# A change to a kernel

A Trainium2 kernel in raw Bass. Each change is traced through the code before it is run; then its result is given, and at the end why.

## The inputs

From the reference program:

~~~python
kernel_name = 'mk_gnn_preln_d4_gnn_r16_37f8c3'
~~~

The reference program's inputs, by name, type and shape:

~~~text
x: float32 [3125, 64]
src: int32 [103125]
dst: int32 [103125]
edge_attr_32: float32 [103125, 32]
edge_attr_64: float32 [103125, 64]
edge_weight: float32 [103125]
edge_weight_n2: float32 [103125]
L0_gnn_W: float32 [64, 64]
L0_gnn_b: float32 [64]
L0_gnn_deg_coeff: float32 [2]
L0_gnn_coeff_param: float32 [3]
L0_gnn_scale_param: float32 [1]
L1_gnn_We: float32 [32, 64]
L1_gnn_be: float32 [64]
L1_gnn_W1: float32 [64, 64]
L1_gnn_b1: float32 [64]
L1_gnn_W2: float32 [64, 64]
L1_gnn_b2: float32 [64]
L1_gnn_eps_gin: float32 []
L1_gnn_gamma: float32 [64]
L1_gnn_beta: float32 [64]
L2_gnn_node_ln_w: float32 [64]
L2_gnn_node_ln_b: float32 [64]
L2_gnn_node_W: float32 [32, 64]
L2_gnn_node_b: float32 [32]
L2_gnn_edge_ln_w: float32 [64]
L2_gnn_edge_ln_b: float32 [64]
L2_gnn_edge_W: float32 [32, 64]
L2_gnn_edge_b: float32 [32]
L2_gnn_red_ln_w: float32 [64]
L2_gnn_red_ln_b: float32 [64]
L2_gnn_red_W: float32 [64, 64]
L2_gnn_red_b: float32 [64]
L3_gnn_W_l: float32 [64, 384]
L3_gnn_W_r: float32 [64, 384]
L3_gnn_att: float32 [6, 64]
L3_gnn_bias: float32 [64]
~~~

## The kernel

This version passes the check below. Parts that the changes do not touch are left out, as marked.

~~~python
import numpy as np
from contextlib import ExitStack, contextmanager
import concourse.bass as bass
from concourse import mybir
F32 = mybir.dt.float32
I32 = mybir.dt.int32
F16 = mybir.dt.float16
BF16 = mybir.dt.bfloat16
ALU = mybir.AluOpType
ACT = mybir.ActivationFunctionType
AX = mybir.AxisListType.X
DVE = mybir.EngineType.DVE
SP = mybir.EngineType.SP
P = 128
N = 3125
E = 103125
D = 64
B = 8
ROWS = B * P
BATCHES = -(-E // (2 * ROWS)) * 2
# ... lines 21 to 26 stand in the diff
NR = -(-N // 64) * 64
MID = NR // 2
LIFT = 4096.0
EXPONENT = 0x7F800000
LEAST = 0x00800000
H = 6
HP = H // 2
HALF = D // 2
WH = D + 1
ZH = D + 2
# ... lines 37 to 39 left out
EARLY_PAIRS = (35, 47)
EARLY_ROWS = 112
class Ctx:
# ... lines 43 to 46 left out
    def sb(self, name, shape, dtype=F32):
        return self.stack.enter_context(self.nc.sbuf_tensor(self.phase + name, shape, dtype))
    def ps(self, name, shape, dtype=F32):
        return self.stack.enter_context(self.nc.psum_tensor(self.phase + name, shape, dtype))
    def sem(self, name):
        self.used.append(self.nc.alloc_semaphore(self.phase + name))
        return self.used[-1]
    def sems(self, *names):
        return [self.sem(n) for n in names]
# ... lines 56 to 65 left out
class Chain:
    def __init__(self, engine, sem):
        self.engine, self.sem, self.count = engine, sem, 0
    def __call__(self, ins):
        self.count += 1
        ins.then_inc(self.sem, 1)
        self.engine.wait_ge(self.sem, self.count)
def pairs(engine, body):
    body(0, False)
    with engine.Fori(1, PAIRS - 1) as t:
        body(t, False)
    body(PAIRS - 1, True)
def by_parity(engine, body):
    for t in (0, 1, 2):
        body(t, t % 2, t // 2)
    with engine.Fori(1, PAIRS // 2 - 1) as u:
        body(2 * u + 1, 1, u)
# ... lines 83 to 88 stand in the diff
    return not empty(not more(t, 1), h)
def behind_one(t, q, m, h):
    return (t, 1, q, m) if h == 0 else (t + 1, 0, 1 - q, m + q)
# ... lines 92 to 102 left out
def wait_past(engine, sem, value):
    if not isinstance(value, int) or value > 0:
        engine.wait_ge(sem, value)
def over(ap, n):
    return ap.unsqueeze(2).to_broadcast([ap.shape[0], ap.shape[1], n])
# ... lines 108 to 111 left out
def setup(nc, k, ins):
    with Ctx(nc, "setup_") as c:
# ... lines 114 to 123 stand in the diff
        za, zb, zc = c.sb("za", [P, TILES]), c.sb("zb", [P, TILES]), c.sb("zc", [P, TILES])
        small = c.sb("small", [P, 16])
        Wlr, tmp = c.sb("Wlr", [P, H * D]), c.sb("tmp", [P, H * D])
        Watt = c.sb("Watt", [P, H])
# ... lines 128 to 137 stand in the diff
            (k.elw[:, :], ins["elw"]), (k.elb[:, :], ins["elb"]), (k.eW[:, :], ins["eWT"]),
            (k.rlw[:, :], ins["rlw"]), (k.rlb[:, :], ins["rlb"]),
# ... lines 140 to 142 left out
        for j in range(HP):
# ... lines 144 to 160 stand in the diff
                step = Chain(pool, pool_s)
# ... lines 162 to 171 stand in the diff
                act.activation(zb[:, :], za[:, :], ACT.Abs).then_inc(act_s, 1)
                act.activation(small[:, 1:2], small[:, 0:1], ACT.Abs).then_inc(act_s, 1)
                act.wait_ge(act_s, 2)
                act.activation(zc[:, :], zb[:, :], ACT.Exp, scale=-1.0).then_inc(act_s, 1)
                act.activation(small[:, 2:3], small[:, 1:2], ACT.Exp, scale=-1.0).then_inc(act_s, 1)
                act.activation(k.coeff_e[:, :], k.coeff_d[:, :], ACT.Exp).then_inc(act_s, 1)
                act.wait_ge(act_s, 5)
                act.activation(zb[:, :], zc[:, :], ACT.Ln, bias=1.0).then_inc(soft_ready, 1)
                act.activation(small[:, 3:4], small[:, 2:3], ACT.Ln, bias=1.0).then_inc(soft_ready, 1)
# ... lines 181 to 186 stand in the diff
                dve.memset(k.nothing[:, :], 0.0)
# ... lines 188 to 196 stand in the diff
                step(dve.tensor_scalar(k.win_node[:, :], zc[:, :], k.col0[:, :], None, ALU.add))
                step(dve.tensor_tensor(k.ident[:, :], k.row0[:, :],
# ... lines 199 to 282 left out
    def dve(self, dve, step, out, in_, tmp, relu=False):
# ... lines 284 to 302 left out
        last = pe.transpose(ps[0:D, b * P:(b + 1) * P], src[:, b, :], k.ident[:, :])
# ... lines 304 to 311 left out
        ps = c.ps("node_ps", [P, 4096])
# ... lines 313 to 345 left out
        agg = c.ps("sums_ps", [P, 2048])
# ... lines 347 to 371 left out
def node2(nc, k, ga):
    with Ctx(nc, "node2_") as c:
        (step_s, hT_ready, gin_ready, ones_ready, m1_ready, r_ready, m2_ready, copied, leaky, h_ready, zT_ready,
         zTs_ready, n_ready, hn_ready, lT_ready, lTs_ready, e_ready, stored, cleared) = c.sems(
# ... lines 376 to 379 left out
        ps = c.ps("node_ps", [P, 4096])
        chunks = [range(b, min(NB, b + 4)) for b in range(0, NB, 4)]
        banks = [range(b, min(NB, b + 8)) for b in range(0, NB, 8)]
        parts = [range(0, 12), range(12, NB)]
        def cols(blocks):
# ... lines 385 to 390 stand in the diff
            def _(pe):
                def turn(src, width, blocks, ready):
# ... lines 393 to 395 left out
                def apply(weights, depth, width, blocks):
                    for b in blocks:
                        last = pe.matmul(ps[:, b * D:b * D + width], k.hT[0:depth, b * P:(b + 1) * P], weights,
                                         start=True, stop=True)
# ... lines 400 to 407 stand in the diff
                    if g % 2 or g == len(chunks) - 1:
# ... lines 409 to 418 left out
                for blocks in chunks:
                    pe.wait_ge(h_ready, 1 if blocks[-1] in parts[0] else 2)
# ... lines 421 to 434 left out
            def _(pool):
                nc.gpsimd.memset(k.hT[D:D + 1, :], 1.0).then_inc(ones_ready, 1)
# ... lines 437 to 443 stand in the diff
                nc.gpsimd.memset(k.acc[1], 0.0).then_inc(cleared, 1)
                pool.wait_ge(cleared, 2)
# ... lines 446 to 449 left out
            def _(act):
                def relu(g):
                    act.wait_ge(m1_ready, g + 1)
                    act.activation(k.hT[0:D, cols(chunks[g])], ps[0:D, cols(chunks[g])], ACT.Relu,
                                   bias=k.b1[:, :]).then_inc(r_ready, 1)
                def copy(i):
                    act.wait_ge(m2_ready, i + 1)
                    act.activation(k.t1[:, rows(banks[i]), :], m2[:, rows(banks[i]), :], ACT.Copy).then_inc(copied, 1)
# ... lines 458 to 466 left out
                for g, blocks in enumerate(chunks):
                    act.wait_ge(zT_ready, g + 1)
                    act.activation(k.hT[0:D, cols(blocks)], ps[0:D, cols(blocks)], ACT.Copy).then_inc(zTs_ready, 1)
                norm.act(act)
                for g, blocks in enumerate(chunks):
                    act.wait_ge(lT_ready, g + 1)
                    act.activation(k.hT[0:HALF, cols(blocks)], ps[0:HALF, cols(blocks)], ACT.Copy).then_inc(lTs_ready, 1)
                norm.act(act)
            @block.vector
            def _(dve):
# ... lines 477 to 490 stand in the diff
                    dve.wait_ge(copied, i + 1)
# ... lines 492 to 536 left out
def node3(nc, k):
    with Ctx(nc, "node3_") as c:
# ... lines 539 to 541 left out
        ps = c.ps("node_ps", [P, 8, 512])
        PER = 7
# ... lines 544 to 579 left out
        step_s, one_summed, two_summed, oT_ready, copied, o_ready, m_ready, e_ready, x_ready, stored = c.sems(
            "dve_step", "summed_by_gpsimd", "summed_by_vector", "heads_t_in_psum", "heads_t_ready", "heads_in_psum", "negative_part_ready", "exp_ready", "x_ready", "out_stored")
        ps = c.ps("node_ps", [P, 4096])
        half = NPAD // 1024 * 512
# ... lines 584 to 639 left out
        self.idx = [c.sb(f"gather_idx{b}", [P, B], I32) for b in range(4)]
        self.gate = c.sem("pool_gate")
        self.idx_loaded = [c.sem(f"idx_loaded{b}") for b in range(4)]
        self.gathered = [c.sem(f"gathered{b}") for b in range(4)]
    def load(self, sp, t, h, q, m):
        b = 2 * q + h
        wait_past(sp, self.gathered[b], B * 16 * m)
        sp.dma_start(self.idx[b][:, :], self.k.src_t[:, bass.ds(t * 2 * B + h * B, B)]
                     ).then_inc(self.idx_loaded[b], 16)
# ... lines 649 to 665 left out
    def loop(self, nc, pool, kept=None, begun=False):
        def body(t, q, m):
            if begun and isinstance(t, int) and t == 0:
                return
            for h in (0, 1):
                if used_batch(t, h):
                    self.gather(nc, pool, t, h, q, m, kept)
        by_parity(pool, body)
# ... lines 674 to 676 left out
        skip_runtime_bounds_check_because="dst is a node's number, 0 to N - 1, or N in the padding")[1]
def onehot(dve, k, out, t, h, row):
    a = row.shape[1]
    own = k.dst_rel[:, bass.ds(t * 2 * B + h * B, B)].unsqueeze(2).unsqueeze(3)
    return dve.tensor_tensor(out.rearrange("p b (a w) -> p b a w", a=a), own.to_broadcast([P, B, a, P // a]),
                             row.unsqueeze(1).to_broadcast([P, B, a, P // a]), ALU.is_equal)
# ... lines 683 to 690 left out
        idx = [c.sb(f"gather_idx{q}", [P, PB], I32) for q in (0, 1)]
# ... lines 692 to 696 left out
        col = [c.sb(f"src_col{q}", [P, PB]) for q in (0, 1)]
# ... lines 698 to 707 left out
        acc = c.ps("sums_ps", [P, 7, 512])
        idx_loaded = [c.sem(f"idx_loaded{q}") for q in (0, 1)]
        gathered = [c.sem(f"gathered{q}") for q in (0, 1)]
# ... lines 711 to 722 left out
        gate = c.sem("pool_gate")
# ... lines 724 to 748 left out
                def body(t, q, m):
                    pool.wait_ge(idx_loaded[q], 16 * (m + 1))
                    wait_past(pool, prod_done, t - 1)
                    wait_past(pool, norms_done, t - 1)
                    pool.sem_inc(gate, 1)
                    for j in range(tiles_of(t)):
                        nc.gpsimd.indirect_dma_start(
                            g[q][:, j, :], None, k.t_wh[:, :],
                            bass.IndirectOffsetOnAxis(ap=idx[q][:, j:j + 1], axis=0)).then_inc(gathered[q], 16)
# ... lines 758 to 786 left out
                def body(t, q, m):
                    pe.wait_ge(lo_ready, t + 1)
                    for j in range(tiles_of(t)):
                        add_up(t, q, j)
                        if j in (1, 5, 9) and more(t, 2):
                            expand(t + 2, q, m + 1, j // 4)
# ... lines 793 to 799 left out
                def rows(t, q, part):
                    a, b = PARTS[part]
                    act.wait_ge(wc_ready, 3 * t + part + 1)
                    wait_past(act, v_done, t - 1)
                    act.activation(wcs[q][:, a:b, :], parts_of(b - a), ACT.Copy).then_inc(wc_read, 1)
# ... lines 805 to 819 left out
                def body(t, q, m):
                    for a in (1, 2, 3):
                        if more(t, 2):
                            rows(t + 2, q, a - 1)
                        if BY_ACT[a] < tiles_of(t):
                            one(t, q, a)
                    if more(t, 1):
                        one(t + 1, 1 - q, 0)
# ... lines 828 to 978 left out
def accumulate(nc, dve, k, ps, rows, t, h, n, added):
    for j, base in enumerate(window_starts(nc, k, DVE, t, h)):
        dve.wait_ge(added[j - 2], n if j != 1 else n + 1)
        acc = k.acc[j % 2][0:rows, bass.ds(base, P)]
        dve.tensor_tensor(acc, acc, ps[0:rows, j, :], ALU.add).then_inc(added[j], 1)
def run_marks(dve, k, ids, src, loop, turn, counts_t, carry_t, carry, ps, step, loaded, ready, turned, carry_ready, carried):
# ... lines 985 to 999 left out
    for i, (before, behind) in enumerate([(k.before, k.behind), (k.kept_before, k.kept_behind)]):
# ... lines 1001 to 1011 left out
    step(dve.tensor_scalar(k.times[:, :], k.times[:, :], 1.0, None, ALU.is_equal))
# ... lines 1013 to 1032 stand in the diff
        loop = c.sb("loop", [P, TILES])
        turn = c.sb("marks", [P, 3, SIDES2])
        counts_t = c.sb("counts_t", [1, P])
        carry_t = c.sb("counts_carry_t", [1, P])
        carry = c.sb("counts_carry", [P, 1])
# ... lines 1038 to 1077 stand in the diff
                mm.then_inc(marks_turned, 1)
# ... lines 1079 to 1140 stand in the diff
        oh = [c.sb(f"onehot{h}", [P, B, P]) for h in (0, 1)]
        msg = [c.sb(f"msg{h}", [P, B, D + 1]) for h in (0, 1)]
# ... lines 1143 to 1151 left out
        sums = c.ps("sums_ps", [D + 1, B, P])
        ea_ready = [c.sem(f"edge_attr_loaded{b}") for b in range(4)]
        (hep_ready, sq1, std1_ready, inv1, he_sc, he_b, cat_ready, catT_ready, rp_ready,
         sq2, std2_ready, inv2, u_sc, u_b, oh_ready, msg_ready, sums_ready, ones_ready) = c.sems(
# ... lines 1156 to 1159 left out
        added = [c.sem(f"added{j}") for j in range(B)]
        row_ready = c.sem("columns_in_psum")
        fixed = c.ps("constants_ps", [P, 512])
        row, ec, rc = fixed[:, 0:P].unsqueeze(1), fixed[:, P:P + HALF], fixed[:, 2 * P:2 * P + D]
        with nc.Block() as block:
            @block.sync
            def _(sp):
                for h in (0, 1):
                    ga.load(sp, 1, h, 1, 0)
                def body(t, q, m):
                    for h in (0, 1):
                        if not used_batch(t, h):
                            continue
                        if used_batch(t, h + 1) and not (isinstance(t, int) and 2 * t + h + 1 < 4):
                            tt, hh, qq, mm = behind_one(t, q, m, h)
                            ga.load(sp, tt, hh, qq, mm)
                        b = 2 * q + h
                        wait_past(sp, hep_ready, 2 * t + h - 3)
                        sp.dma_start(ea[b][:, :, :].rearrange("p i e -> p (i e)"), k.ea64[bass.ds(2 * t + h, 1)].rearrange("a f e -> (a f) e")
                                     ).then_inc(ea_ready[b], 16)
# ... lines 1180 to 1296 left out
                def add(n, h, t):
                    dve.wait_ge(sums_ready, n)
                    accumulate(nc, dve, k, sums, D + 1, t, h, n, added)
# ... lines 1300 to 1340 left out
        ga = Gather(c, k, k.t_h3, lambda b, j: g[b][:, j, :], hcTp_ready)
# ... lines 1342 to 1344 left out
                def load(t, h):
                    n = 2 * t + h + 1
                    sp.wait_ge(hcTp_ready, n)
                    sp.wait_ge(oht_ready, n)
                    sp.dma_start(drow[h][:, :], k.dst_row[bass.ds(2 * t + h, 1), :].to_broadcast([P, ROWS])
                                 ).then_inc(rows_ready[h], 16)
                    for j, base in enumerate(window_starts(nc, k, SP, t, h)):
                        sp.dma_start(win[h][:, j, :], k.t_h3[bass.ds(base, P), :]
                                     ).then_inc(win_ready[h], 16)
# ... lines 1354 to 1463 left out
                def body(t, first, last):
                    for h in (0, 1):
                        if empty(last, h):
                            continue
                        n = 2 * t + h + 1
                        if not empty(last, h + 1):
                            turned(n + 1, 1 - h)
                        if not (first and h == 0):
                            store(n - 1, 1 - h, 2 * t + h - 1, t - 1 + h)
# ... lines 1473 to 1531 left out
    GROUPS = (range(0, HP), range(HP, H))
# ... lines 1533 to 1542 left out
        loaded, cleared, ahead, back, ends_ready, ends_turned, endsT_ready, carryT_ready, carry_turned, carry_ready = c.sems(
            "scores_loaded", "tables_cleared", "scanned_ahead", "scanned_back", "ends_ready", "ends_t_in_psum",
            "ends_t_ready", "carry_t_ready", "carry_in_psum", "carry_ready")
        from_before, from_behind, m_ready, p_ready, counted, total_ready, log_ready, inverted, a_ready, stored = c.sems(
            "joined_before", "joined_behind", "shifted_ready", "exp_ready", "counted", "total_ready", "log_ready",
            "inverse_ready", "alpha_ready", "alpha_stored")
# ... lines 1549 to 1680 left out
def edge3b(nc, k):
    POOL_T, ACT_T = range(0, 5), range(5, 8)
    with Ctx(nc, "edge3b_") as c:
# ... lines 1684 to 1687 left out
        oh = [c.sb(f"onehot{h}", [P, B, P]) for h in (0, 1)]
        alp = [c.ps(f"alpha_ps{h}", [P, H * B]) for h in (0, 1)]
        sums = [c.ps(f"sums_ps{i}", [P, HP, P]) for i in range(4)]
        row = c.ps("columns_ps", [P, 1, P])
# ... lines 1692 to 1694 left out
        alp_ready, al_ready, hp_pool, hp_act, oh_ready, zeroed = c.sems(
            "alpha_in_psum", "alpha_ready", "weighted_by_gpsimd",
            "weighted_by_scalar", "onehot_ready", "accumulator_zeroed")
        summed = [c.sem(f"sums_in_psum{j}") for j in range(B)]
        added = [c.sem(f"added{j}") for j in range(B)]
# ... lines 1700 to 1705 left out
        with nc.Block() as block:
# ... lines 1707 to 1725 left out
                def body(t, last):
                    for h in (0, 1):
                        if empty(last, h):
                            continue
                        n = 2 * t + h + 1
                        pool.wait_ge(st_ready[h], 16 * (t + 1))
                        pool.wait_ge(summed[B - 1], n)
                        pool.wait_ge(al_ready, n)
                        weigh(nc.gpsimd, h, POOL_T).then_inc(hp_pool, 1)
# ... lines 1735 to 1782 left out
            def _(dve):
# ... lines 1784 to 1798 left out
                def body(t, last):
                    for h in (0, 1):
# ... lines 1801 to 1805 left out
                        for j, base in enumerate(window_starts(nc, k, DVE, t, h)):
                            dve.wait_ge(summed[j], n + 2 if j == B - 1 else n)
                            dve.wait_ge(added[j - 2], n + starts[j - 2] - (j < 2))
                            acc = acc3[j % 2][:, :, bass.ds(base, P)]
                            dve.tensor_tensor(acc, acc, sums[j % 4][:, :, :], ALU.add).then_inc(added[j], 1)
                pairs(dve, body)
def build(nc, ins, out):
    k = Kept()
    dram = lambda name, shape: nc.dram_tensor(name, shape, F32).ap()
    k.t_wh = dram("table_wh", (NPAD, WH))
    k.t_h = dram("table_h", (NPAD, D))
# ... lines 1817 to 1822 stand in the diff
        ins["src_t"], ins["dst_row"], ins["ea32"], ins["ea64"], ins["dst_seq"])
    with Ctx(nc) as c:
# ... lines 1825 to 1830 left out
        k.dst_i = c.sb("dst_i", [P, TILES], I32)
        k.src_f = c.sb("src_f", [P, TILES])
        k.dst_rel = c.sb("dst_rel", [P, TILES])
        k.win_node = c.sb("win_node", [P, TILES])
        k.w_pos = c.sb("w_pos", [P, TILES])
        k.w_neg = c.sb("w_neg", [P, TILES])
        k.ident = c.sb("ident", [P, P])
# ... lines 1838 to 1843 stand in the diff
        k.W0 = c.sb("W0", [D + 1, D])
        widths = [2, 3, 1, 1, D, HALF, D, D, D, D, H * D]
        k.vectors = c.sb("vectors", [P, sum(widths)])
        (k.deg_coeff, k.coeff, k.scale, k.eps_gin, k.be, k.eb, k.gamma, k.beta, k.rb, k.bias3, k.att_row) = (
            k.vectors[:, sum(widths[:i]):sum(widths[:i + 1])] for i in range(len(widths)))
        k.coeff_d = c.sb("coeff_d", [P, 3])
# ... lines 1850 to 1857 stand in the diff
        k.nlw = c.sb("nlw", [D, 1])
# ... lines 1859 to 1887 left out
            node1(nc, k)
# ... lines 1889 to 1894 stand in the diff
            k.before, k.behind, k.kept_before, k.kept_behind, k.times = (
                layers.sb(name, [P, TILES]) for name in (
# ... lines 1897 to 1899 left out
            with Ctx(nc, "table2_") as shared:
                cat = [shared.sb(f"cat{b}", [P, B // 2, 2, D]) for b in range(4)]
                turned = shared.sem("cat_t_in_psum")
                ga = Gather(shared, k, k.t_hn, lambda b, j: cat[b][:, j % 4, j // 4, 0:HALF], turned)
# ... lines 1904 to 1912 left out
def kernel(x, src, dst, edge_attr_32, edge_attr_64, edge_weight, edge_weight_n2, L0_gnn_W, L0_gnn_b,
# ... lines 1914 to 1920 left out
    def padded(a, rows, fill=0):
# ... lines 1922 to 1925 left out
    def by_tile(a, fill=0):
        return np.ascontiguousarray(padded(a, TILES * P, fill).reshape(TILES, P).T)
# ... lines 1928 to 1933 stand in the diff
    def row(a):
# ... lines 1935 to 1937 left out
    def col(a):
        return np.ascontiguousarray(np.asarray(a).reshape(-1, 1))
# ... lines 1940 to 1942 left out
    arrays = {
        "x": padded(x, NPAD),
        "src_t": by_tile(src), "dst_t": by_tile(dst, N),
# ... lines 1946 to 1954 stand in the diff
        "elw": col(L2_gnn_edge_ln_w), "elb": col(L2_gnn_edge_ln_b),
# ... lines 1956 to 1965 left out
    ins = {name[3:]: nc.dram_tensor(name, a.shape, mybir.dt.from_np(a.dtype), kind="ExternalInput").ap()
# ... lines 1967 to 1970 left out
~~~

## The check

Each version is built for the chip and then run in the instruction-level simulator with its race detector on. The run must end, and the outputs must be finite and agree with the reference within bounds. A version can fail by a data race, a semaphore race, a deadlock, NaN or inf, wrong values, a read of memory that it has not written, or a refusal by the build. The simulator fills memory that was never written with NaN and refuses most reads of bytes that still belong to an earlier tile.

## Change 1, to the kernel above

~~~diff
--- before.py
+++ after.py
@@ -21,6 +21,8 @@
 TILES = BATCHES * B
 PAIRS = BATCHES // 2
 USED = -(-E // ROWS)
+GROUP = 4
+GROUPS = -(-USED // (2 * GROUP)) * 2
 NB = -(-(N + P) // P)
 NPAD = NB * P
 PB = 2 * B
@@ -83,6 +85,17 @@
         body(2 * u + 2, 0, u + 1)
     for t in (PAIRS - 2, PAIRS - 1):
         body(t, t % 2, t // 2)
+def by_groups(engine, body):
+    body(0)
+    with engine.Fori(1, GROUPS // 2 - 1) as u:
+        body(u)
+    body(GROUPS // 2 - 1)
+def live(n):
+    return not isinstance(n, int) or n < USED
+def batch_starts(nc, k, engine, n):
+    return nc.values_load_multi_w_load_instructions(
+        k.dst_i[0:1, bass.ds(n * B, B)], [engine], min_val=0, max_val=N,
+        skip_runtime_bounds_check_because="dst is a node's number, 0 to N - 1, or N in the padding")[1]
 def empty(last, h):
     return last and h >= USED - (BATCHES - 2)
 def used_batch(t, h):
@@ -114,10 +127,13 @@
         loaded, chain_s, pool_s, act_s, z_ready, soft_ready, done, x_loaded = c.sems(
             "params_loaded", "dve_step", "pool_step", "act_step",
             "softplus_arg_ready", "softplus_parts_ready", "fold_in_psum", "x_loaded")
-        zero_ready, zero_stored = c.sems("zeros_ready", "zeros_stored")
+        zero_ready, zero_stored, run_ready, run_stored, blocks_ready = c.sems(
+            "zeros_ready", "zeros_stored", "src_numbers_ready", "src_numbers_stored", "blocks_cleared")
         zeros = c.sb("zeros", [H * B, P])
         w2 = c.sb("deg_v", [P, TILES])
         norm = Norm(c, k)
+        run_i = c.sb("src_run_i", [P, TILES], I32)
+        run_h = c.sb("src_run_h", [P, TILES], F16)
         w1 = c.sb("adj_v", [P, TILES])
         dst_f = c.sb("dst_f", [P, TILES])
         base_i = c.sb("base_i", [P, TILES], I32)
@@ -128,10 +144,11 @@
         loads = [
             (k.vectors[:, :], ins["vectors"].partition_broadcast(P)),
             (k.src_i[:, :], ins["src_t"]), (k.dst_i[:, :], ins["dst_t"]),
-            (w1[:, :], ins["w_t"]), (w2[:, :], ins["w2_t"]),
+            (w1[:, :], ins["w_t"]), (w2[:, :], ins["w2_t"]), (run_i[:, :], k.src_run),
             (base_i[:, :], ins["dst_t"][0:1, :].to_broadcast([P, TILES])),
             (k.W0[0:D, :], ins["W0"]), (k.W0[D:D + 1, :], ins["b0"]),
-            (k.We[:, :], ins["We"]), (k.W1[:, :], ins["W1"]), (k.b1[:, :], ins["b1"]),
+            (k.W1[0:D, :], ins["W1"]), (k.W1[D:P, :], ins["W1"]), (k.b1[:, :], ins["b1"]),
+            (k.be_col[0:D, :], ins["be"]),
             (k.W2[0:D, :], ins["W2"]), (k.W2[D:D + 1, :], ins["b2"]),
             (k.nW[0:D, :], ins["nWT"]), (k.nW[D:D + 1, :], ins["nb"]),
             (k.nlw[:, :], ins["nlw"]), (k.nlb[:, :], ins["nlb"]),
@@ -144,17 +161,25 @@
             for o in range(2):
                 loads.append((k.Wl_h[o * D:(o + 1) * D, j, :],
                               ins["Wl"][:, (2 * j + o) * D:(2 * j + o + 1) * D]))
+        blocks = [(k.We[32 * a:32 * a + 32, a * D:(a + 1) * D], ins["We"]) for a in range(4)]
         with nc.Block() as block:
             @block.sync
             def _(sp):
                 sp.dma_start(k.x[:, :, :], ins["x"].rearrange("(p b) d -> p b d", p=P)).then_inc(x_loaded, 16)
-                for dst, src in loads[8:]:
+                for dst, src in loads[9:]:
+                    sp.dma_start(dst, src).then_inc(loaded, 16)
+                sp.wait_ge(blocks_ready, 1)
+                for dst, src in blocks:
                     sp.dma_start(dst, src).then_inc(loaded, 16)
                 sp.wait_ge(zero_ready, 1)
                 for n in range(USED, BATCHES):
                     sp.dma_start(k.scores_d[:, n:n + 1].rearrange("h a b e -> h (a b) e"), zeros[:, :]
                                  ).then_inc(zero_stored, 16)
-                sp.wait_ge(loaded, 16 * len(loads))
+                sp.wait_ge(run_ready, 1)
+                sp.dma_start(k.t_src.rearrange("n e -> (n e)").rearrange("(p e) -> p e", p=P), run_h[:, :]
+                             ).then_inc(run_stored, 16)
+                sp.wait_ge(run_stored, 16)
+                sp.wait_ge(loaded, 16 * (len(loads) + len(blocks)))
                 sp.wait_ge(zero_stored, 16 * (BATCHES - USED))
             @block.gpsimd
             def _(pool):
@@ -162,10 +187,11 @@
                 exact = dict(allow_small_or_imprecise_dtypes=True)
                 pool.iota(k.row0[:, :], pattern=[[1, P]], base=0, channel_multiplier=0, **exact)
                 step(pool.iota(k.col0[:, :], pattern=[[0, 1]], base=0, channel_multiplier=1, **exact))
+                pool.iota(k.node_col[:, :], pattern=[[1, NB]], base=-MID, channel_multiplier=NB, **exact)
                 pool.iota(k.node_row[:, :], pattern=[[1, NR]], base=-MID, channel_multiplier=0, **exact)
             @block.scalar
             def _(act):
-                for dst, src in loads[:8]:
+                for dst, src in loads[:9]:
                     act.dma_start(dst, src).then_inc(loaded, 16)
                 norm.act(act)
                 act.wait_ge(z_ready, 1)
@@ -181,6 +207,8 @@
             @block.vector
             def _(dve):
                 step = Chain(dve, chain_s)
+                dve.memset(k.We[:, :], 0.0).then_inc(blocks_ready, 1)
+                dve.memset(k.be_col[D:P, :], 0.0)
                 dve.memset(zeros[:, :], 0.0).then_inc(zero_ready, 1)
                 dve.memset(k.eps[:, :], 1e-5)
                 dve.memset(k.tiny[:, :], 1e-30)
@@ -188,9 +216,11 @@
                 step(dve.memset(k.coeff_s[:, :], 0.0))
                 dve.wait_ge(x_loaded, 16)
                 norm.dve(dve, step, k.h[:, :, :], k.x[:, :, :], k.t1[:, :, :], relu=True)
-                dve.wait_ge(loaded, 16 * len(loads))
+                dve.wait_ge(loaded, 16 * (len(loads) + len(blocks)))
                 dve.wait_ge(pool_s, 1)
                 step(dve.tensor_copy(k.src_f[:, :], k.src_i[:, :]))
+                dve.tensor_scalar(run_h[:, :], run_i[:, :], float(-MID), None, ALU.add).then_inc(run_ready, 1)
+                step(dve.tensor_scalar(k.be_col[0:D, :], k.be_col[0:D, :], LIFT, None, ALU.mult))
                 step(dve.tensor_copy(dst_f[:, :], k.dst_i[:, :]))
                 step(dve.tensor_copy(zc[:, :], base_i[:, :]))
                 step(dve.tensor_tensor(k.dst_rel[:, :], dst_f[:, :], zc[:, :], ALU.subtract))
@@ -385,6 +415,7 @@
             return slice(blocks[0] * P, (blocks[-1] + 1) * P)
         def rows(blocks):
             return slice(blocks[0], blocks[-1] + 1)
+        both = k.acc_both.rearrange("p (q b) -> p b q", b=NB)
         m2 = tiles3(ps[:, 0:NB * D], NB)
         with nc.Block() as block:
             @block.tensor
@@ -400,8 +431,8 @@
                     return last
                 def first(g):
                     pe.wait_ge(gin_ready, g + 1)
-                    pe.matmul(ps[0:D, cols(chunks[g])], k.W1[:, :], k.acc[1][0:D, cols(chunks[g])],
-                              start=True, stop=True).then_inc(m1_ready, 1)
+                    pe.matmul(ps[0:D, cols(chunks[g])].rearrange("p (b q) -> p b q", q=P), k.W1[:, :],
+                              both[:, rows(chunks[g]), :], start=True, stop=True).then_inc(m1_ready, 1)
                 def second(g):
                     pe.wait_ge(r_ready, g + 1)
                     last = apply(k.W2[:, :], D + 1, D, chunks[g])
@@ -437,7 +468,7 @@
                 pool.wait_ge(ones_ready, 1)
                 nc.gpsimd.memset(k.wh[:, :, HALF:D], 0.0).then_inc(ones_ready, 1)
                 pool.wait_ge(ones_ready, 2)
-                pool.wait_ge(gin_ready, len(chunks))
+                pool.wait_ge(m1_ready, len(chunks))
                 nc.gpsimd.memset(k.acc[0], 0.0).then_inc(cleared, 1)
                 pool.wait_ge(h_ready, 2)
                 pool.wait_ge(cleared, 1)
@@ -477,14 +508,12 @@
                 step = Chain(dve, step_s)
                 s = norm.stat
                 step(dve.tensor_scalar(k.eps1[:, :], k.eps_gin[:, :], 1.0, None, ALU.add))
-                step(dve.tensor_tensor(k.acc[0][0:D, :], k.acc[0][0:D, :], k.acc[1][0:D, :], ALU.add))
-                sums = k.acc[0][0:D, :].rearrange("p (q b) -> p b q", b=NB)
                 own = ps[0:D, 0:NPAD].rearrange("p (b q) -> p b q", b=NB)
-                gin = k.acc[1][0:D, :].rearrange("p (b q) -> p b q", b=NB)
+                gin = both[0:D, :, :]
                 for g, blocks in enumerate(chunks):
                     dve.wait_ge(hT_ready, g + 1)
                     dve.scalar_tensor_tensor(gin[:, rows(blocks), :], own[:, rows(blocks), :], k.eps1[0:D, :],
-                                             sums[:, rows(blocks), :], ALU.mult, ALU.add).then_inc(gin_ready, 1)
+                                             gin[:, rows(blocks), :], ALU.mult, ALU.add).then_inc(gin_ready, 1)
                 step(dve.tensor_tensor(k.x[:, :, :], k.x[:, :, :], rows_over(k.beta[:, :], NB), ALU.add))
                 for i, bank in enumerate(banks):
                     t = k.t1[:, rows(bank), :]
@@ -1013,20 +1042,24 @@
     step(dve.tensor_tensor(k.times[:, :], k.times[:, :], loop[:, :], ALU.mult))
     step(dve.tensor_scalar(k.times[:, :], k.times[:, :], 1.0, None, ALU.add))
 def edge1(nc, k):
+    RING = 12
+    PART = [(NB * p // GROUP, NB * (p + 1) // GROUP) for p in range(GROUP)]
+    TAKEN = GROUP - 1
     with Ctx(nc, "edge1_") as c:
-        g = [c.sb(f"src_rows{b}", [P, B, D]) for b in range(4)]
-        ea = [c.sb(f"edge_attr{b}", [32, ROWS]) for b in range(4)]
+        idx = [c.sb(f"gather_idx{p}", [P, B], I32) for p in range(TAKEN)]
+        g = [c.sb(f"src_rows{p}", [P, B, D]) for p in range(TAKEN)]
+        ea = [c.sb(f"edge_attr{p}", [P, 2 * P]) for p in range(GROUP)]
         oh = [c.sb(f"onehot{h}", [P, B, P]) for h in (0, 1)]
         msg = [c.sb(f"msg{h}", [P, B, D]) for h in (0, 1)]
+        srcb = [c.sb(f"src_everywhere{v}", [P, ROWS], F16) for v in (0, 1)]
+        ring = [c.sb(f"onehot_src{r}", [P, ROWS], F16) for r in range(RING)]
+        rowsT = c.sb("src_rows_t", [P, ROWS])
+        h16 = c.sb("h_halves", [P, NB, 2 * D], F16)
+        high_ready = c.sem("high_halves_ready")
         m = [c.ps(f"msg_ps{h}", [P, B, D]) for h in (0, 1)]
-        sp_ = [c.ps(f"sums_ps{h}", [D, B, P]) for h in (0, 1)]
+        sp_ = [c.ps(f"sums_ps{h}", [P, B // 2, P]) for h in (0, 1)]
+        rowsTp = c.ps("src_rows_t_ps", [P, ROWS])
         row = c.ps("columns_ps", [P, 1, P])
-        ea_ready = [c.sem(f"edge_attr_loaded{b}") for b in range(4)]
-        oh_ready, m_ready, msg_ready, sums_ready = c.sems(
-            "onehot_ready", "msg_in_psum", "msg_ready", "sums_in_psum")
-        ga = Gather(c, k, k.t_h, lambda b, j: g[b][:, j, :], m_ready)
-        added = [c.sem(f"added{j}") for j in range(B)]
-        cleared = c.sem("accumulators_cleared")
         row_ready = c.sem("columns_in_psum")
         ids = c.sb("dst_seq", [P, TILES + 2], I32)
         src = c.sb("src_seq", [P, TILES], I32)
@@ -1038,40 +1071,98 @@
         marks = c.ps("marks_ps", [P, 512])
         marks_step, seq_loaded, marks_ready, marks_turned, count_ready, count_turned = c.sems(
             "marks_step", "sequences_loaded", "marks_ready", "marks_in_psum", "counts_carry_ready", "counts_carry_in_psum")
+        idx_loaded = [c.sem(f"idx_loaded{p}") for p in range(TAKEN)]
+        gathered = [c.sem(f"gathered{p}") for p in range(TAKEN)]
+        ea_loaded = [c.sem(f"edge_attr_loaded{p}") for p in range(GROUP)]
+        srcb_loaded = [c.sem(f"src_loaded{v}") for v in (0, 1)]
+        added = [c.sem(f"added{j}") for j in range(B)]
+        (oh_ready, m_ready, msg_ready, sums_ready, hot_ready, hot_used, rowsT_ready, prepared,
+         gate) = c.sems(
+            "onehot_ready", "msg_in_psum", "msg_ready", "sums_in_psum", "onehot_src_ready",
+            "onehot_src_used", "src_rows_t_ready", "buffers_prepared", "pool_gate")
         with nc.Block() as block:
             @block.sync
             def _(sp):
-                ga.load(sp, 0, 0, 0, 0)
-                def body(t, q, m):
-                    for h in (0, 1):
-                        if not used_batch(t, h):
-                            continue
-                        if used_batch(t, h + 1):
-                            tt, hh, qq, mm = behind_one(t, q, m, h)
-                            ga.load(sp, tt, hh, qq, mm)
-                        b = 2 * q + h
-                        wait_past(sp, m_ready, 2 * t + h - 1)
-                        sp.dma_start(ea[b][:, :], k.ea32[bass.ds(2 * t + h, 1)].rearrange("a f e -> (a f) e")
-                                     ).then_inc(ea_ready[b], 16)
-                by_parity(sp, body)
+                def numbers(gi, v):
+                    wait_past(sp, hot_ready, NB * (gi - 1))
+                    sp.dma_start(srcb[v][:, :], k.t_src[bass.ds(GROUP * gi + TAKEN, 1), :].to_broadcast([P, ROWS])
+                                 ).then_inc(srcb_loaded[v], 16)
+                def body(u):
+                    for v in (0, 1):
+                        gi = 2 * u + v
+                        for p in range(TAKEN):
+                            if not live(GROUP * gi + p):
+                                continue
+                            wait_past(sp, gathered[p], 16 * B * gi)
+                            sp.dma_start(idx[p][:, :], k.src_t[:, bass.ds((GROUP * gi + p) * B, B)]
+                                         ).then_inc(idx_loaded[p], 16)
+                        if live(GROUP * gi + GROUP + TAKEN):
+                            numbers(gi + 1, 1 - v)
+                        for p in range(GROUP):
+                            n = GROUP * gi + p
+                            if live(n):
+                                wait_past(sp, m_ready, n - TAKEN)
+                                sp.dma_start(ea[p][:, :], k.ea32[bass.ds(n, 1)].rearrange("a f e -> (a f) e")
+                                             ).then_inc(ea_loaded[p], 16)
+                numbers(0, 0)
+                by_groups(sp, body)
             @block.gpsimd
             def _(pool):
-                ga.loop(nc, pool)
+                def body(u):
+                    for v in (0, 1):
+                        gi = 2 * u + v
+                        for p in range(TAKEN):
+                            if not live(GROUP * gi + p):
+                                continue
+                            pool.wait_ge(idx_loaded[p], 16 * (gi + 1))
+                            wait_past(pool, m_ready, GROUP * gi + p - TAKEN)
+                            pool.sem_inc(gate, 1)
+                            for j in range(B):
+                                nc.gpsimd.indirect_dma_start(
+                                    g[p][:, j, :], None, k.t_h[:, :],
+                                    bass.IndirectOffsetOnAxis(ap=idx[p][:, j:j + 1], axis=0)
+                                    ).then_inc(gathered[p], 16)
+                by_groups(pool, body)
             @block.tensor
             def _(pe):
-                def messages(n, h, q, m_):
-                    b = 2 * q + h
-                    pe.wait_ge(msg_ready, n)
-                    pe.wait_ge(ea_ready[b], 16 * (m_ + 1))
-                    pe.wait_ge(ga.gathered[b], B * 16 * (m_ + 1))
-                    pe.matmul(m[h][:, :, :], k.ident[:, :], g[b][:, :, :], start=True, stop=False)
+                def select(gi, b0, b1):
+                    for b in range(b0, b1):
+                        if b == 0:
+                            wait_past(pe, rowsT_ready, gi)
+                        pe.wait_ge(hot_ready, NB * gi + b + 1)
+                        for o in (0, 512):
+                            mm = pe.matmul(rowsTp[:, o:o + 512], h16[:, b, :], ring[b % RING][:, o:o + 512],
+                                           start=(b == 0), stop=(b == NB - 1))
+                        mm.then_inc(hot_used, 1)
+                def messages(gi, v, p):
+                    n, h = GROUP * gi + p, p % 2
+                    wait_past(pe, msg_ready, n - 1)
+                    pe.wait_ge(ea_loaded[p], 16 * (gi + 1))
+                    if p < TAKEN:
+                        pe.wait_ge(gathered[p], 16 * B * (gi + 1))
+                        pe.matmul(m[h][:, :, :], k.ident[:, :], g[p][:, :, :], start=True, stop=False)
+                    else:
+                        pe.wait_ge(rowsT_ready, gi + 1)
+                        for j in range(B):
+                            pe.matmul(m[h][:, j, :], rowsT[:, j * P:(j + 1) * P], k.stacked[:, :],
+                                      start=(j == 0), stop=False)
+                    for i in (0, 1):
+                        mm = pe.matmul(m[h][:, 4 * i:4 * i + 4, :], ea[p][:, i * P:(i + 1) * P],
+                                       k.We.rearrange("p (a d) -> p a d", a=4), start=False, stop=(i == 1))
+                    mm.then_inc(m_ready, 1)
+                def sums(gi, v, p):
+                    n, h = GROUP * gi + p, p % 2
+                    pe.wait_ge(msg_ready, n + 1)
+                    pe.wait_ge(oh_ready, n + 1)
+                    wait_past(pe, added[B - 1], n - 1)
                     for j in range(B):
-                        mm = pe.matmul(m[h][:, j, :], ea[b][:, j * P:(j + 1) * P], k.We[:, :],
-                                       start=False, stop=(j == B - 1))
-                    mm.then_inc(m_ready, 1)
-                pe.sem_inc(sums_ready, 2)
-                pe.sem_inc(m_ready, 2)
-                messages(1, 0, 0, 0)
+                        mm = pe.matmul(sp_[h][j % 2 * D:(j % 2 + 1) * D, j // 2, :], msg[h][:, j, :],
+                                       oh[h][:, j, :], start=True, stop=True)
+                    mm.then_inc(sums_ready, 1)
+                pe.wait_ge(prepared, 1)
+                select(0, 0, NB)
+                messages(0, 0, 0)
+                messages(0, 0, 1)
                 pe.wait_ge(marks_ready, 1)
                 for i in range(3):
                     mm = pe.matmul(marks[0:SIDES2, i * P:(i + 1) * P], turn[:, i, :], k.ident[:, :], start=True, stop=True)
@@ -1079,62 +1170,106 @@
                 pe.wait_ge(count_ready, 1)
                 pe.matmul(marks[:, 3 * P:3 * P + 1], carry_t[:, :], k.ident[0:1, 0:1], start=True,
                           stop=True).then_inc(count_turned, 1)
-                def body(t, q, m_):
-                    for h in (0, 1):
-                        if not used_batch(t, h):
-                            continue
-                        n = 2 * t + h + 1
-                        if used_batch(t, h + 1):
-                            tt, hh, qq, mm = behind_one(t, q, m_, h)
-                            messages(n + 1, hh, qq, mm)
-                        pe.wait_ge(added[B - 1], n)
-                        pe.wait_ge(oh_ready, n)
-                        pe.wait_ge(msg_ready, n + 2)
-                        for j in range(B):
-                            mm = pe.matmul(sp_[h][:, j, :], msg[h][:, j, :], oh[h][:, j, :],
-                                           start=True, stop=True)
-                        mm.then_inc(sums_ready, 1)
-                by_parity(pe, body)
+                sums(0, 0, 0)
+                def body(u):
+                    for v in (0, 1):
+                        gi = 2 * u + v
+                        for p in range(GROUP):
+                            b0, b1 = PART[p]
+                            one = (gi, v, p + 1) if p < TAKEN else (gi + 1, 1 - v, 0)
+                            two = (gi, v, p + 2) if p + 2 < GROUP else (gi + 1, 1 - v, p + 2 - GROUP)
+                            ahead = live(GROUP * gi + GROUP + TAKEN)
+                            if ahead:
+                                select(gi + 1, b0, b0 + 2)
+                            if live(GROUP * gi + p + 1):
+                                sums(*one)
+                            if ahead:
+                                select(gi + 1, b0 + 2, b0 + 4)
+                            if live(GROUP * gi + p + 2):
+                                messages(*two)
+                            if ahead:
+                                select(gi + 1, b0 + 4, b1)
+                by_groups(pe, body)
             @block.scalar
             def _(act):
-                act.sem_inc(msg_ready, 2)
+                def relu(gi, v, p):
+                    n, h = GROUP * gi + p, p % 2
+                    act.wait_ge(m_ready, n + 1)
+                    wait_past(act, sums_ready, n - 1)
+                    act.activation(msg[h][:, :, :], m[h][:, :, :], ACT.Relu).then_inc(msg_ready, 1)
+                def take(gi):
+                    act.wait_ge(hot_used, NB * (gi + 1))
+                    wait_past(act, m_ready, GROUP * gi)
+                    act.activation(rowsT[:, :], rowsTp[:, :], ACT.Identity, bias=k.be_col[:, :]).then_inc(rowsT_ready, 1)
                 act.dma_start(ids[:, 0:TILES], k.dst_seq[0:P * TILES].rearrange("(q e) -> q e", q=P)
                               ).then_inc(seq_loaded, 16)
                 act.dma_start(ids[:, TILES:TILES + 2],
                               k.dst_seq[TILES:TILES + P * TILES].rearrange("(q e) -> q e", q=P)[:, 0:2]
                               ).then_inc(seq_loaded, 16)
                 act.dma_start(src[:, :], k.src_run[:, :]).then_inc(seq_loaded, 16)
-                def body(t, last):
-                    for h in (0, 1):
-                        if empty(last, h):
-                            continue
-                        n = 2 * t + h + 1
-                        act.wait_ge(m_ready, n + 2)
-                        act.wait_ge(sums_ready, n)
-                        act.activation(msg[h][:, :, :], m[h][:, :, :], ACT.Relu).then_inc(msg_ready, 1)
-                pairs(act, body)
+                act.activation(h16[:, :, 0:D], k.h[:, :, :], ACT.Copy, scale=LIFT).then_inc(high_ready, 1)
+                take(0)
+                relu(0, 0, 0)
+                relu(0, 0, 1)
+                def body(u):
+                    for v in (0, 1):
+                        gi = 2 * u + v
+                        for p in range(GROUP):
+                            two = (gi, v, p + 2) if p + 2 < GROUP else (gi + 1, 1 - v, p + 2 - GROUP)
+                            if live(GROUP * gi + p + 2):
+                                relu(*two)
+                        if live(GROUP * gi + GROUP + TAKEN):
+                            take(gi + 1)
+                by_groups(act, body)
             @block.vector
             def _(dve):
-                dve.sem_inc(added[B - 2], 1)
-                dve.sem_inc(added[B - 1], 2)
-                for acc in k.acc:
-                    dve.memset(acc, 0.0).then_inc(cleared, 1)
+                def hot(gi, v, u, b):
+                    if b == 0:
+                        dve.wait_ge(srcb_loaded[v], 16 * (u + 1))
+                    wait_past(dve, hot_used, NB * gi + b + 1 - RING)
+                    dve.tensor_scalar(ring[b % RING][:, :], srcb[v][:, :], k.node_col[:, b:b + 1], None,
+                                      ALU.is_equal).then_inc(hot_ready, 1)
+                def onehot_of(n, h):
+                    dve.tensor_tensor(oh[h][:, :, :], over(k.dst_rel[:, bass.ds(n * B, B)], P),
+                                      row[:, :, :].to_broadcast([P, B, P]), ALU.is_equal).then_inc(oh_ready, 1)
+                def add(n, h, j, base):
+                    if j > 1:
+                        dve.wait_ge(added[j - 2], n + 1)
+                    else:
+                        wait_past(dve, added[B - 2 + j], n)
+                    half = slice(j % 2 * D, (j % 2 + 1) * D)
+                    acc = k.acc_both[half, bass.ds(base, P)]
+                    dve.tensor_tensor(acc, acc, sp_[h][half, j // 2, :], ALU.add).then_inc(added[j], 1)
+                dve.wait_ge(high_ready, 1)
+                dve.scalar_tensor_tensor(h16[:, :, D:2 * D], k.h[:, :, :], LIFT, h16[:, :, 0:D], ALU.mult,
+                                         ALU.subtract).then_inc(prepared, 1)
+                for b in range(NB):
+                    hot(0, 0, 0, b)
                 dve.tensor_copy(row[:, 0, :], k.row0[:, :]).then_inc(row_ready, 1)
                 dve.wait_ge(row_ready, 1)
-                onehot(dve, k, oh[0][:, :, :], 0, 0, row[:, :, :]).then_inc(oh_ready, 1)
-                dve.wait_ge(cleared, 2)
+                onehot_of(0, 0)
+                onehot_of(1, 1)
+                dve.memset(k.acc_both, 0.0).then_inc(prepared, 1)
+                dve.wait_ge(prepared, 2)
                 run_marks(dve, k, ids, src, loop, turn, counts_t, carry_t, carry, marks, Chain(dve, marks_step),
                           seq_loaded, marks_ready, marks_turned, count_ready, count_turned)
-                def body(t, last):
-                    for h in (0, 1):
-                        if empty(last, h):
-                            continue
-                        n = 2 * t + h + 1
-                        if not empty(last, h + 1):
-                            onehot(dve, k, oh[1 - h][:, :, :], t + h, 1 - h, row[:, :, :]).then_inc(oh_ready, 1)
-                        dve.wait_ge(sums_ready, n + 2)
-                        accumulate(nc, dve, k, sp_[h], D, t, h, n, added)
-                pairs(dve, body)
+                def body(u):
+                    for v in (0, 1):
+                        gi = 2 * u + v
+                        for p in range(GROUP):
+                            n, h = GROUP * gi + p, p % 2
+                            b0, b1 = PART[p]
+                            ahead = live(GROUP * gi + GROUP + TAKEN)
+                            if not live(n):
+                                continue
+                            dve.wait_ge(sums_ready, n + 1)
+                            if live(n + 2):
+                                onehot_of(n + 2, h)
+                            for j, base in enumerate(batch_starts(nc, k, DVE, n)):
+                                add(n, h, j, base)
+                                if ahead and b0 + j < b1:
+                                    hot(gi + 1, 1 - v, u + v, b0 + j)
+                by_groups(dve, body)
 def edge2(nc, k, cat, ga, catTp_ready):
     with Ctx(nc, "edge2_") as c:
         ea = [c.sb(f"edge_attr{b}", [P, B // 2, P]) for b in range(4)]
@@ -1817,6 +1952,7 @@
     k.t_hn = dram("table_hn", (NPAD, HALF))
     k.t_h3 = dram("table_h3", (NPAD, D))
     k.kept = dram("kept_rows", (BATCHES, P, B * D))
+    k.t_src = nc.dram_tensor("table_src", (BATCHES, ROWS), F16).ap()
     k.scores_d = dram("scores_by_head", (H, BATCHES, B, P))
     k.src_run = ins["src_run"]
     k.src_t, k.dst_row, k.ea32, k.ea64, k.dst_seq = (
@@ -1838,6 +1974,8 @@
         k.row0 = c.sb("row0", [P, P])
         k.stacked = c.sb("stacked", [P, D])
         k.col0 = c.sb("col0", [P, 1])
+        k.node_col = c.sb("node_col", [P, NB])
+        k.be_col = c.sb("be_col", [P, 1])
         k.tiny = c.sb("tiny", [P, 1])
         k.eps = c.sb("eps", [P, 1])
         k.center = c.sb("center", [D, D])
@@ -1850,8 +1988,8 @@
         k.coeff_e = c.sb("coeff_e", [P, 3])
         k.coeff_s = c.sb("coeff_s", [P, 3])
         k.eps1 = c.sb("eps1", [P, 1])
-        k.We = c.sb("We", [32, D])
-        k.W1 = c.sb("W1", [D, D])
+        k.We = c.sb("We", [P, 4 * D])
+        k.W1 = c.sb("W1", [P, D])
         k.b1 = c.sb("b1", [D, 1])
         k.W2 = c.sb("W2", [D + 1, D])
         k.nW = c.sb("nW", [D + 1, HALF])
@@ -1889,6 +2027,7 @@
         with Ctx(nc, "layers_") as layers:
             k.accT = layers.sb("accT", [P, HP * NPAD])
             k.hT = k.accT[0:D + 1, NPAD:2 * NPAD]
+            k.acc_both = k.accT[:, 0:NPAD]
             k.acc = [k.accT[0:D + 1, 0:NPAD], k.accT[0:D + 1, 2 * NPAD:3 * NPAD]]
             k.t2 = k.accT[:, 2 * NPAD:2 * NPAD + NB * D].rearrange("p (b d) -> p b d", b=NB)
             k.starts, k.ends, k.keeps = k.src_f, k.w_pos, k.w_neg
@@ -1928,6 +2067,9 @@
     def by_half_batch_t(a):
         a = by_batch_t(a).reshape(BATCHES, a.shape[1], 2, ROWS // 2)
         return np.ascontiguousarray(a.transpose(0, 2, 1, 3).reshape(BATCHES, -1, ROWS // 2))
+    def by_four_tiles(a):
+        a = by_batch_t(a).reshape(BATCHES, a.shape[1], 2, 4, P)
+        return np.ascontiguousarray(a.transpose(0, 3, 1, 2, 4).reshape(BATCHES, 4 * a.shape[1], 2 * P))
     def by_batch_t(a):
         a = padded(a, TILES * P)
         return np.ascontiguousarray(a.reshape(BATCHES, ROWS, a.shape[1]).transpose(0, 2, 1))
@@ -1946,9 +2088,9 @@
         "src_run": padded(src, TILES * P).reshape(P, TILES),
         "dst_row": padded(dst, TILES * P, N).reshape(BATCHES, ROWS), "dst_seq": seq,
         "w_t": by_tile(edge_weight), "w2_t": by_tile(edge_weight_n2),
-        "ea32": by_batch_t(edge_attr_32), "ea64": by_half_batch_t(edge_attr_64),
+        "ea32": by_four_tiles(edge_attr_32), "ea64": by_half_batch_t(edge_attr_64),
         "W0": L0_gnn_W, "b0": row(L0_gnn_b),
-        "We": L1_gnn_We, "W1": L1_gnn_W1, "b1": col(L1_gnn_b1),
+        "We": L1_gnn_We, "be": col(L1_gnn_be), "W1": L1_gnn_W1, "b1": col(L1_gnn_b1),
         "W2": L1_gnn_W2, "b2": row(L1_gnn_b2),
         "nWT": np.asarray(L2_gnn_node_W).T, "nb": row(L2_gnn_node_b),
         "nlw": col(L2_gnn_node_ln_w), "nlb": col(L2_gnn_node_ln_b),
~~~

### Trace

1. Hunks, in order.
   - Constants and helpers: GROUP=4 and GROUPS, plus `by_groups`, `live`, `batch_starts`.
   - Setup: `run_i`, `run_h`, `blocks_ready`, `run_ready` and `run_stored`. The loads split moves from 8 to 9. `We` becomes block-diagonal and `W1` doubled; `be_col` and `node_col` are new.
   - node2: `both` over `acc_both`, one 128-deep first matmul, and the pool memset now waits on `m1_ready`.
   - edge1: rebuilt with 3 gathered batches per group and a fourth made by one-hot matmuls (`srcb`, 12-slot `ring`, `h16`, `rowsTp`, `rowsT`), and new `sp_` shapes.
   - Build and host: `t_src`, `acc_both`, `by_four_tiles`, `be`.

2. Constants. BATCHES=102, TILES=816, USED=101, GROUPS=26, NB=26, NPAD=3328, MID=1568. `by_groups` runs u=0, 1..11, 12. For u=12, gi is 24 and 25 and n=96..103, of which 96..100 are live. The largest gi in the Fori is 23, where 4*23+7=99 is live, so the always-true `live` on registers is right. Group 25 holds only batch 100 at p=0, so no selection is needed for it, and `ahead` is false at gi=24 (103).

3. Setup. Are the act loads still the same ones? vectors, src, dst, w1, w2, run_i, base, W0, b0 make nine, matching `loads[:9]`. The block DMAs wait on `blocks_ready`, incremented by the memset of `We`. `be_col[D:P]` is memset and `be_col[0:D]` is loaded, so these are disjoint. SP waits `run_ready`, which DVE gives after `loaded`; SP has issued every load before that wait, so there is no cycle. Values from -1568 to 1759 are exact in fp16. `t_src` holds 102*1024=104448=128*816 elements. Other waiters on `loaded` in the left-out lines cannot be checked.

4. PSUM in edge1. `m` takes 2 banks, `sp_` is 4*128*4=2048 bytes each so 2, `rowsTp` 2, `row` 1, `marks` 1: eight in all. SBUF growth is about 25 KB per partition; the whole total cannot be formed from the printed lines.

5. Message arithmetic. `by_four_tiles` puts tile 4i+a on partitions 32a..32a+31, columns i*P onward. `We` has block a at rows 32a, columns aD, so output columns 4i..4i+3 get their own tiles. For p=3, `start=(j==0)` clears the bank's bits and j=1..7 then overwrite their own columns, as the Trainium skill's PSUM page describes for `first_mm`; the edge-attribute matmuls add. The bias enters as be*LIFT in the high half only.

6. Buffers of the gathered path. `ea[p]` reload waits `m_ready` n-3, meaning batch n-4 is finished. Pool waits the same value for `g[p]`. `idx[p]` waits gathered 128*gi. `m[h]` waits `msg_ready` n-1, meaning batch n-2 was read. `sp_[h]` waits `added[7]` n-1; each of the two add chains is in order and `sums` n-2 is consumed. j=6 reads the even half of `sp_[h]`: is it covered by added[7]? add 6 is issued before add 7 on DVE, whose queue is FIFO, and add 6 at batch n-2 is also waited by batch n-1's add 0, though PE looks only at added[7]. DVE's next instruction after an op starts when the pipe has emptied, so add 6 is not the leading suspicion.

7. `srcb`. `numbers(gi+1, 1-v)` waits `hot_ready` 26*gi, which finishes group gi-1, the last reader of that slot. DVE waits `16*(u+v+1)` for group gi+1: v=0 gives load u+1 of slot 1, v=1 gives load u+2 of slot 0. Both agree.

8. The ring. `hot` writes `ring[b % RING]` after `wait_past(dve, hot_used, NB * gi + b + 1 - RING)`. The slot is taken from b, but the wait counts linearly through groups. Within a group slot b%12 was last used by b-12, count 26gi+b-11, which matches. Across groups, is 26 a multiple of 12? It is not; b=24 uses slot 0 and b=25 uses slot 1, then the next group's b=0 and b=1 use them again.

9. Numbers for group 2, b=0: the wait is hot_used >= 52+1-12=41. Slot 0 was last read by `select` of group 1, b=24, whose increment is number 26+25=51. For b=1 the wait is 42 and the needed value 52. For b=2 the slot's last reader is b=14 of group 1, count 41, and the wait 43 covers it. So only b=0 and b=1 are short, by ten.

10. Might another wait close it? DVE issues hot(2, b=0) in gi=1, p=0, n=4, after `dve.wait_ge(sums_ready, 5)`. PE issues `sums(1,..,0)` in gi=0, p=3. PART is (0,6), (6,13), (13,19), (19,26), so the PE order there is: select b=19,20; sums of batch 4; select b=21,22; messages of batch 5; select b=23,24,25. The fifth increment of `sums_ready` comes before the matmuls of b=24 and b=25. `onehot_of(6)` has no wait, `batch_starts` reads `dst_i`, and `add(4,0,0)` waits `added[6]`>=4, DVE's own increment. Nothing there waits for hot_used 51.

11. Group 1's own b=0,1 are safe by a different line: `select(0, 0, NB)` precedes `sums(0,0,0)` on PE, whose matmuls complete in program order, so `sums_ready`>=1 covers b=24,25 of group 0. From group 2 on, that cover is gone. A middle trip u=5, v=0 behaves the same: wait 26*11-11=275, needed 285.

12. Is DVE likely to be early? PE still has select 21,22, messages with waits on loads, and 23 ahead of b=24. DVE has one one-hot, one add and a register load. Overlap is possible, and no happens-before edge exists in either case.

13. Deadlock. DVE's hot in batch n needs selects that PE issues after earlier parts' hots, all already done; PE's first select of a part needs hots DVE issues after `sums(n)`, already issued. `take(gi+1)` needs `m_ready` 4gi+4 and relus whose messages precede it. No cycle appears.

14. node2. Pool clears `acc[0]` after all `m1_ready`, since the matmuls now read that region; `both[0:D]` is updated in place by DVE before `gin_ready`. The 128-row `W1` adds both halves.

15. Weighing: the unordered write of `ring[0]` and `ring[1]` by `dve.tensor_scalar` against PE's read of group gi's b=24,25 is met at group 2 on every run. Values might also be spoiled, but the race detector should meet the unordered pair first. The forecast is a data race.

Verdict before the run: it fails with a data race (chance of passing: 5 in 100).

### Result

The version failed with a data race.

~~~text
RaceCondition: Single-core race (core 0)
WRITE(edge1_onehot_src0) without proper synchronization with prior op READ(edge1_onehot_src0) which is PE instruction #6721, but this WRITE is only synchronized with PE instructions through #6711.
Prior Instruction I-4722 :  PE Matmult wait:S[edge1_onehot_src_ready]>=51 out=[dt.float32@edge1_src_rows_t_ps_set:[[1024, 128], [1, 512]]] in=[dt.float16@edge1_onehot_src0_set:[[1024, 128], [1, 512]], dt.float16@edge1_h_halves_set+3072:[[3328, 128], [1, 128]]] start_tensor_calc=False stop_tensor_calc=False tile_size=(128, 128) tile_position=(0, 0) 
Current Instruction I-6033 : DVE TensorScalarPtr wait:S[edge1_onehot_src_used]>=41 out=[dt.float16@edge1_onehot_src0_set:[[1024, 128], [1, 1024]]] in=[dt.float16@edge1_src_everywhere0_set:[[1024, 128], [1, 1024]], dt.float32@node_col_set:[[26, 128], [1, 1]]] op0=AluOpType.is_equal reverse0=False op1=AluOpType.bypass reverse1=False apply_transpose=False is_tensor_scalar_addr=False is_scalar_tensor_tensor=False is_tensor_tensor_scan=False negate_second_output=False  update:S[edge1_onehot_src_ready]++1
~~~

## Trying a fix

Steps 8 to 10 found this: I-6033 is `hot(2, b=0)`, waiting for 41, against PE #6721 of b=24, whose increment is 51. The wait must count the slot's true last reader: 26·gi-1+b for b=0 and 1. Correcting it avoids the unknown space of `RING = 13`.

~~~diff
--- before.py
+++ after.py
@@ -1227,5 +1227,6 @@
                     if b == 0:
                         dve.wait_ge(srcb_loaded[v], 16 * (u + 1))
-                    wait_past(dve, hot_used, NB * gi + b + 1 - RING)
+                    gap = RING if b >= NB % RING else NB % RING
+                    wait_past(dve, hot_used, NB * gi + b + 1 - gap)
                     dve.tensor_scalar(ring[b % RING][:, :], srcb[v][:, :], k.node_col[:, b:b + 1], None,
                                       ALU.is_equal).then_inc(hot_ready, 1)
~~~

For b=0 and 1 the distance becomes 26 % 12 = 2, so group 2 waits for 51 and 52. Both selections stand on PE before anything that needs a later `hot`, and the messages of batch 5 ahead of them need only loads and relus already reachable, so no cycle is seen. Space is unchanged. The remaining risk is a fault in the last trip, in `node2` or in left-out code that the failed run did not reach. Chance of passing: 80 in 100.

The patched version passed the check.

The check accepts the new wait, and it also accepts the last trip and `node2`, which the failed run had not reached; the patched version was not run on a chip. It cures the fault: `gap` is 2 only for b=0 and 1, where the wait now names the slot's last reader exactly. No buffer is added, and the overlap of those two writes with PE's reads is given up. For b=2 to 11 the untouched wait still asks two more than needed.

## Why change 1 failed

The rule that decides comes from the code: a reuse wait must cover the slot's last reader. Before the change `edge1` had no ring of source one-hots; it gathered all its batches, and the old loads into `ea` waited on `m_ready` for their buffers. The Trainium skill's architecture page calls unsynchronised concurrent access a real hazard, so on a chip DVE could overwrite one-hots still being read; no chip run was made to show wrong values.

The trace in hindsight. The forecast was right, by the real cause; steps 8 to 10 decided it. One reason, in step 6, is too general: the Trainium skill's VectorE page says that a next op which is not held starts before the pipe has emptied. By that page's model add 7 is held, since its PSUM input starts in another quadrant than add 6's, so the step's conclusion stands. Step 11's exemption of group 1 holds: `select(0, 0, NB)` precedes the first sums on PE. Step 6 left add 6 against the rewrite of `sp_` resting on DVE order, and PE waits only on `added[B - 1]`; the patched version keeps those lines, which the check accepts, though that settles nothing about the chip. Space, which step 4 left open, is settled for the build: the patched version allocates what the failing one did, and passes. Step 3 left other waiters on `loaded` to omitted lines; the patched version has them unchanged.

To carry over. When a ring's slot index restarts each group but its reuse wait counts across groups, check that the ring length divides the group's length; otherwise compute the last reader for the first slots of the next group, past any group that a prologue happens to cover.
